# A change to a kernel

A Trainium2 kernel in raw Bass for eight cores. Each change is traced through the code before it is run; then its result is given, and at the end why.

## The kernel

This version passes the check below.

~~~python
from contextlib import ExitStack
import concourse.bass as bass
from concourse import mybir
ALU = mybir.AluOpType
ACT = mybir.ActivationFunctionType
AX = mybir.AxisListType
F32 = mybir.dt.float32
P = 128
LAYERS = 2
RANK = 2
CORES = 8
TB = 128
SB = 2
MATS = TB
BATCHES = TB // MATS
PIECES = 1
SIDE = 128
PAIRS = SIDE // SB
GROUP = 8
GROUPS = SIDE // GROUP
GROUP_PAIRS = GROUP // SB
STEP = 32
STEP_GROUPS = STEP // GROUP
STEP_PAIRS = STEP // SB
ROUNDS = SIDE // STEP
SLOTS = 3
RINGS = 2
K_SLOTS = 8
FIRSTS = RANK + 1
DEPTHS = {"dve": 4, "pool": 3}
WARMUPS = 28
PARTS = 2
LAG = 3
AHEAD = 3
LENT = 59
PHASES = (("k", 0), ("q", 0), ("q", 1), ("k", 1))
def build(nc, x, base, q_factors, k_factors, out):
    STRIPS, HALVES = x.shape[:2]
    M = base.shape[2]
    FACTORS = FIRSTS + RANK * M
    E = P // M
    BLOCKS = STRIPS // PAIRS
    PIECE = SIDE // E
    PIECE_PAIRS = PIECE // SB
    TILES = [(h, bl) for h in range(HALVES) for bl in range(BLOCKS)]
    STEPS = [(tile, p, r) for tile in range(len(TILES)) for p in range(len(PHASES)) for r in range(ROUNDS)]
    K_STEPS = [step for step, (_, p, _) in enumerate(STEPS) if PHASES[p][0] == "k"]
    assert x.shape[2] == 1 and TB == SIDE and STEP == 2 * PIECE
    early, late = range(PIECE), range(PIECE, STEP)
    items = {
        "dve": [("first", early)] + [("piece", (layer, bl)) for layer, bl in ((0, 0), (1, 0), (0, 1), (1, 1))],
        "pool": [("first", late)] + [("rows", (h, layer, r, those)) for h in range(HALVES) for layer in range(LAYERS)
                                     for r in range(ROUNDS) for those in (early, late)],
    }
    def chunks_of(step):
        if step == 0:
            return [("dve", range(0, 1)), ("act", range(1, 2)), ("dve", range(2, 3)), ("act", range(3, 4))]
        tile, p, _ = STEPS[step - 1]
        if p % 2 == 0:
            return [("dve", range(0, 2)), ("dve", range(2, 4))]
        if tile < BLOCKS:
            return [("act", range(0, 3)), ("dve", range(3, 4))]
        return [("act", range(0, 2)), ("pool", range(2, 3)), ("dve", range(3, 4))]
    with ExitStack() as ctx:
        def sb(name, shape):
            return ctx.enter_context(nc.sbuf_tensor(name, shape, F32))
        def sem(name):
            return ctx.enter_context(nc.semaphore(name))
        tiles_sb = [sb(f"tile{h}", [P, PAIRS, SIDE, SB]) for h in range(2)]
        ring = sb("ring", [P, RINGS, STEP, M, E])
        q_table = sb("q_table", [P, LAYERS, ROUNDS, STEP, M])
        k_table = sb("k_table", [P, K_SLOTS, STEP, M])
        pieces = sb("pieces", [P, 2, PIECE, M])
        ident = sb("ident", [P, P])
        same_e = sb("same_e", [P, E])
        same_m = sb("same_m", [P, M])
        same_m_of_piece = sb("same_m_of_piece", [P, M])
        base_sb = sb("base_sb", [P, LAYERS, M])
        warm = sb("warm", [P, 1])
        late_factors = sb("dve_factors", [P, 2, PIECE, FACTORS])
        pool_factors = sb("pool_factors", [P, DEPTHS["pool"], PIECE, FACTORS])
        diags = {b: sb(f"{b}_diag", [P, PIECE, M]) for b in items}
        columns = nc.dram_tensor("columns", [LAYERS, BLOCKS, E, M, PIECE * M], F32).ap()
        prod = ctx.enter_context(nc.psum_tensor("prod", [P, SLOTS, GROUP, P], F32))
        mask = ctx.enter_context(nc.psum_tensor("mask", [P, E], F32))
        idle = ctx.enter_context(nc.psum_tensor("idle", [P, P], F32))
        lent = tiles_sb[1][:, LENT:, :, :].rearrange("p a t w -> p (a t w)")
        early_factors = [lent[:, i * PIECE * FACTORS:(i + 1) * PIECE * FACTORS].rearrange("p (r f) -> p r f", f=FACTORS)
                         for i in range(2)]
        factors = {"dve": early_factors + [late_factors[:, i, :, :] for i in range(2)],
                   "pool": [pool_factors[:, i, :, :] for i in range(DEPTHS["pool"])]}
        def factors_of(b, i):
            if b == "dve" and i == DEPTHS[b]:
                return 2
            return i % DEPTHS[b]
        base_loaded = sem("base_loaded")
        x_loaded = [sem(f"x_loaded{c}") for c in range(GROUPS)]
        stored = [sem(f"stored{c}") for c in range(GROUPS)]
        factors_loaded = {b: [sem(f"{b}_factors_loaded{i}") for i in range(DEPTHS[b])] for b in items}
        ident_zero = sem("ident_zero")
        ident_ready = sem("ident_ready")
        masks_ready = sem("masks_ready")
        base_ready = sem("base_ready")
        warmed = sem("warmed")
        multiplied_out = {b: sem(f"{b}_multiplied_out") for b in items}
        summed = {b: sem(f"{b}_summed") for b in items}
        built = {b: sem(f"{b}_built") for b in items}
        saved = [sem(f"saved{i}") for i in range(LAYERS * BLOCKS)]
        k_loaded = [sem(f"k_loaded{i}") for i in range(K_SLOTS)]
        filled = {b: [sem(f"{b}_filled{i}") for i in range(RINGS)] for b in ("dve", "act", "pool")}
        multiplied = sem("multiplied")
        act_evac = sem("act_evac")
        dve_evac = sem("dve_evac")
        part_multiplied = sem("part_multiplied")
        part_added = sem("part_added")
        def group(tile, p, b):
            return (tile * len(PHASES) + p) * GROUPS + b
        def evacuated(tile, p, b):
            return (act_evac, dve_evac)[p % 2], (tile * 2 + p // 2) * GROUPS + b + 1
        def filled_by(step, slot):
            b = next(b for b, slots in chunks_of(step) if slot in slots)
            before = sum(o == b for s in range(step % RINGS, step, RINGS) for o, _ in chunks_of(s))
            those = [slots for o, slots in chunks_of(step) if o == b]
            return filled[b][step % RINGS], before + next(i for i, slots in enumerate(those) if slot in slots) + 1
        def wait_spread(eng, step):
            for _, slots in chunks_of(step):
                eng.wait_ge(*filled_by(step, slots[0]))
        def built_by(b, kind, what):
            return built[b], items[b].index((kind, what)) + 1
        def k_slot(step):
            return K_STEPS.index(step) % K_SLOTS
        def k_loads(step):
            return K_STEPS.index(step) // K_SLOTS + (k_slot(step) > 0)
        def table_of(step):
            tile, p, r = STEPS[step]
            kind, layer = PHASES[p]
            return k_table[:, k_slot(step), :, :] if kind == "k" else q_table[:, layer, r, :, :]
        def factor_dmas(b, i):
            return E if items[b][i][0] == "piece" else 1
        def factors_there(b, i):
            those = [o for o in range(i + 1) if factors_of(b, o) == factors_of(b, i)]
            return factors_loaded[b][factors_of(b, i)], sum(factor_dmas(b, o) for o in those) * 16
        def make(eng, b, i):
            kind, what = items[b][i]
            count = PIECE
            sums = sum(2 if o == "rows" else 1 for o, _ in items[b][:i])
            diag, factor = diags[b][:, :, :], factors[b][factors_of(b, i)]
            first = factor[:, :, :RANK].rearrange("p r (f o) -> p r f o", o=1).broadcast_to([P, count, RANK, M])
            of_diag = factor[:, :, RANK:FIRSTS].broadcast_to([P, count, M])
            second = factor[:, :, FIRSTS:].rearrange("p r (f n) -> p r f n", f=RANK)
            same = same_m_of_piece if kind == "piece" else same_m
            if kind == "first":
                entries = k_table[:, 0, what.start:what.stop, :]
            elif kind == "piece":
                entries = pieces[:, i % 2, :, :]
            else:
                h, layer, r, those = what
                entries = q_table[:, layer, r, those.start:those.stop, :]
            eng.wait_ge(*factors_there(b, i))
            if i:
                eng.wait_ge(built[b], i)
            eng.tensor_tensor(diag, same[:, :].rearrange("p (o n) -> p o n", o=1).broadcast_to([P, count, M]),
                              of_diag, ALU.mult).then_inc(multiplied_out[b], 1)
            eng.tensor_tensor(second, second, first, ALU.mult).then_inc(multiplied_out[b], 1)
            if kind == "piece" and i > 2:
                eng.wait_ge(saved[i - 3], 16)
            if kind == "rows":
                eng.wait_ge(base_ready, 1)
                eng.wait_ge(multiplied_out[b], i * 2 + 1)
                eng.tensor_tensor(diag, diag, base_sb[:, layer, :].rearrange("p (o n) -> p o n", o=1).broadcast_to(
                    [P, count, M]), ALU.add).then_inc(summed[b], 1)
                sums += 1
                if h:
                    wait_spread(eng, STEPS.index((h * BLOCKS - 1, PHASES.index(("q", layer)), r)))
            eng.wait_ge(multiplied_out[b], i * 2 + 2)
            eng.tensor_tensor(entries, second[:, :, 0, :], second[:, :, 1, :], ALU.add).then_inc(summed[b], 1)
            eng.wait_ge(summed[b], sums + 1)
            eng.tensor_tensor(entries, entries, diag, ALU.add).then_inc(built[b], 1)
        def ready_to_spread(eng, step, slots):
            tile, p, r = STEPS[step]
            if step >= RINGS:
                before = STEPS[step - RINGS]
                eng.wait_ge(multiplied, group(*before[:2], before[2] * STEP_GROUPS + slots[-1]) + 1)
            if step == 0:
                eng.wait_ge(built["dve" if slots[-1] * GROUP < late.start else "pool"], 1)
            elif PHASES[p][0] == "k":
                eng.wait_ge(k_loaded[k_slot(step)], k_loads(step) * 32)
            else:
                those = early if slots[-1] * GROUP < late.start else late
                eng.wait_ge(*built_by("pool", "rows", (TILES[tile][0], PHASES[p][1], r, those)))
        def matrices(slots):
            return slice(slots.start * GROUP, slots.stop * GROUP)
        def spread_e(step, slots, e):
            return ring[:, step % RINGS, matrices(slots), :, e], table_of(step)[:, matrices(slots), :]
        def spread_all(step, slots, of_e):
            shape = [P, len(slots) * GROUP, M, E]
            return (ring[:, step % RINGS, matrices(slots), :, :],
                    table_of(step)[:, matrices(slots), :].rearrange("p j (n o) -> p j n o", o=1).broadcast_to(shape),
                    of_e[:, :].rearrange("p (a b e) -> p a b e", a=1, b=1).broadcast_to(shape), ALU.mult)
        def tile_of(tile, p, b):
            kind, layer = PHASES[p]
            buf = tiles_sb[(tile + 1 - layer) % 2]
            if kind == "k":
                return buf[:, b * GROUP_PAIRS:(b + 1) * GROUP_PAIRS, :, :]
            return buf[:, :, b * GROUP:(b + 1) * GROUP, :]
        def products(tile, p, b):
            v = prod[:, group(tile, p, b) % SLOTS, :, :]
            if PHASES[p][0] == "k":
                return v.rearrange("p (a w) t -> p a t w", w=SB)
            return v.rearrange("p t (a w) -> p a t w", w=SB)
        part_pairs = GROUP_PAIRS // PARTS
        def in_parts(tile, p, b):
            return group(tile, p, b) >= group(len(TILES), 0, 0) - SLOTS
        def parts_of(b):
            first = (b - (GROUPS - SLOTS)) * PARTS + 1
            return [(first + i, slice(i * part_pairs, (i + 1) * part_pairs)) for i in range(PARTS)]
        block = ctx.enter_context(nc.Block())
        def load_factors(eng, b, i):
            kind, what = items[b][i]
            before = [o for o in range(i) if factors_of(b, o) == factors_of(b, i)]
            if before:
                eng.wait_ge(built[b], before[-1] + 1)
            there, loaded = factors[b][factors_of(b, i)], factors_loaded[b][factors_of(b, i)]
            if kind == "rows":
                h, layer, r, those = what
                first = r * STEP + those.start
                eng.dma_start(there.rearrange("p r f -> p (r f)"),
                              q_factors[layer, h, 0][:, first * FACTORS:(first + PIECE) * FACTORS]
                              ).then_inc(loaded, 16)
            elif kind == "first":
                eng.dma_start(there.rearrange("p (a w) f -> p a (w f)", w=SB),
                              k_factors[0, what.start // SB:what.stop // SB, 0, :, :].rearrange("a p f -> p a f")
                              ).then_inc(loaded, 16)
            else:
                layer, bl = what
                for share in range(E):
                    first = bl * PAIRS + share * PIECE_PAIRS
                    some = k_factors[layer, first:first + PIECE_PAIRS, 0, :, :].rearrange("a (m e) f -> e m a f", e=E)
                    eng.dma_start(there[share * M:(share + 1) * M, :, :].rearrange("p (a w) f -> p a (w f)", w=SB),
                                  some[0]).then_inc(loaded, 16)
        @block.sync
        def _(sp):
            def strips(of, tile, those):
                h, bl = TILES[tile]
                first = bl * PAIRS
                return of[first + those.start:first + those.stop, h, 0, :, :, :].rearrange("a p t w -> p a t w")
            def load_x(tile, c):
                those = slice(c * GROUP_PAIRS, (c + 1) * GROUP_PAIRS)
                sp.dma_start(tiles_sb[tile % 2][:, those, :, :], strips(x, tile, those)).then_inc(x_loaded[c], 16)
            def store(tile, c):
                first = c * GROUP_PAIRS
                if not in_parts(tile, 3, c):
                    sp.wait_ge(*evacuated(tile, 3, c))
                    sp.dma_start(strips(out, tile, slice(first, first + GROUP_PAIRS)), tile_of(tile, 3, c)
                                 ).then_inc(stored[c], 16)
                    return
                for n, part in parts_of(c):
                    sp.wait_ge(part_added, n)
                    sp.dma_start(strips(out, tile, slice(first + part.start, first + part.stop)),
                                 tile_of(tile, 3, c)[:, part, :, :]).then_inc(stored[c], 16)
            def save(n):
                layer, bl = items["dve"][n + 1][1]
                sp.wait_ge(built["dve"], n + 2)
                sp.dma_start(columns[layer, bl].rearrange("e m f -> (e m) f"),
                             pieces[:, (n + 1) % 2, :, :].rearrange("p r n -> p (r n)")).then_inc(saved[n], 16)
            def load_columns(i):
                step = K_STEPS[i]
                tile, p, r = STEPS[step]
                what = PHASES[p][1], TILES[tile][1]
                if i >= K_SLOTS:
                    wait_spread(sp, K_STEPS[i - K_SLOTS])
                sp.wait_ge(saved[items["dve"].index(("piece", what)) - 1], 16)
                for half in range(STEP // PIECE):
                    some = columns[what[0], what[1], r * (STEP // PIECE) + half]
                    sp.dma_start(k_table[:, i % K_SLOTS, half * PIECE:(half + 1) * PIECE, :].rearrange("p r n -> p (r n)"),
                                 some.rearrange("m (o f) -> m o f", o=1).broadcast_to([M, E, PIECE * M])
                                 ).then_inc(k_loaded[i % K_SLOTS], 16)
            def load_first_x(c):
                if c >= AHEAD:
                    sp.wait_ge(x_loaded[c - AHEAD], 16)
                load_x(0, c)
            load_factors(sp, "dve", 0)
            load_first_x(0)
            load_factors(sp, "pool", 0)
            load_first_x(1)
            sp.dma_start(base_sb[:, :, :], base.rearrange("l p n -> p l n")).then_inc(base_loaded, 16)
            load_first_x(2)
            load_factors(sp, "pool", 1)
            load_first_x(3)
            save(0)
            load_first_x(4)
            load_columns(1)
            load_first_x(5)
            load_columns(2)
            load_factors(sp, "pool", 2)
            load_first_x(6)
            load_columns(3)
            load_first_x(7)
            for c in range(8, GROUPS):
                load_first_x(c)
                if c % 2:
                    load_factors(sp, "pool", (c + 1) // 2 - 2)
            load_factors(sp, "dve", 2)
            load_factors(sp, "dve", 3)
            for i in range(7, 1 + 2 * LAYERS * ROUNDS):
                load_factors(sp, "pool", i)
            save(1)
            for i in range(K_SLOTS // 2, K_SLOTS):
                load_columns(i)
            load_factors(sp, "dve", 4)
            save(2)
            save(3)
            for step, (tile, p, r) in enumerate(STEPS):
                if p in (1, 2):
                    i = (2 * tile + p) * ROUNDS + r
                    if K_SLOTS <= i < len(K_STEPS):
                        load_columns(i)
                if p in (1, 2) and tile % BLOCKS == BLOCKS - 1 and tile + 1 < len(TILES):
                    for half in range(2):
                        load_factors(sp, "pool", 1 + ((TILES[tile + 1][0] * LAYERS + p - 1) * ROUNDS + r) * 2 + half)
                if p == 3:
                    for c in range(r * STEP_GROUPS, (r + 1) * STEP_GROUPS):
                        if tile + 1 == len(TILES):
                            store(tile, c)
                            continue
                        sp.wait_ge(multiplied, group(tile, p, c) + 1)
                        load_x(tile + 1, c)
                        if c >= LAG:
                            store(tile, c - LAG)
                    if r == ROUNDS - 1 and tile + 1 < len(TILES):
                        for c in range(GROUPS - LAG, GROUPS):
                            store(tile, c)
            for c in range(GROUPS):
                sp.wait_ge(stored[c], (len(TILES) + (PARTS - 1) * in_parts(len(TILES) - 1, 3, c)) * 16)
        @block.gpsimd
        def _(pool):
            pool.memset(ident[:, :], 0.0).then_inc(ident_zero, 1)
            pool.wait_ge(ident_zero, 1)
            pool.affine_select(out=ident[:, :], in_=ident[:, :], compare_op=ALU.not_equal, fill=1.0,
                               base=0, pattern=[[-1, P]], channel_multiplier=1).then_inc(ident_ready, 1)
            pool.wait_ge(masks_ready, 4)
            for i in range(len(items["pool"])):
                make(pool, "pool", i)
            for step in range(1, len(STEPS)):
                for b, slots in chunks_of(step):
                    if b == "pool":
                        ready_to_spread(pool, step, slots)
                        pool.tensor_tensor(*spread_all(step, slots, same_e)).then_inc(filled["pool"][step % RINGS], 1)
        @block.vector
        def _(dve):
            def spread(step, at=None):
                for i, (b, slots) in enumerate(chunks_of(step)):
                    if b == "dve" and at in (None, i):
                        ready_to_spread(dve, step, slots)
                        dve.tensor_tensor(*spread_all(step, slots, mask)).then_inc(filled["dve"][step % RINGS], 1)
            def evacuate(tile, p, b):
                there = tile_of(tile, p, b)
                if in_parts(tile, p, b):
                    for n, part in parts_of(b):
                        dve.wait_ge(part_multiplied, n)
                        dve.tensor_tensor(there[:, part, :, :], products(tile, p, b)[:, part, :, :],
                                          there[:, part, :, :], ALU.add).then_inc(part_added, 1)
                    return
                dve.wait_ge(multiplied, group(tile, p, b) + 1)
                dve.tensor_tensor(there, products(tile, p, b), there, ALU.add).then_inc(dve_evac, 1)
            dve.wait_ge(ident_ready, 1)
            dve.tensor_reduce(same_m[:, :], ident[:, :].rearrange("p (m e) -> p m e", e=E), AX.X, ALU.add
                              ).then_inc(masks_ready, 1)
            dve.tensor_reduce(same_e[:, :], ident[:, :].rearrange("p (m e) -> p e m", e=E), AX.X, ALU.add
                              ).then_inc(masks_ready, 1)
            dve.tensor_reduce(mask[:, :], ident[:, :].rearrange("p (m e) -> p e m", e=E), AX.X, ALU.add
                              ).then_inc(masks_ready, 1)
            dve.tensor_reduce(same_m_of_piece[:, :], ident[:, :].rearrange("p (e m) -> p m e", e=E), AX.X, ALU.add
                              ).then_inc(masks_ready, 1)
            dve.wait_ge(masks_ready, 4)
            make(dve, "dve", 0)
            spread(0, at=0)
            make(dve, "dve", 1)
            spread(0, at=2)
            dve.wait_ge(base_loaded, 16)
            dve.tensor_tensor(base_sb[:, :, :], base_sb[:, :, :],
                              same_m[:, :].rearrange("p (o n) -> p o n", o=1).broadcast_to([P, LAYERS, M]),
                              ALU.add).then_inc(base_ready, 1)
            for step, (tile, p, r) in enumerate(STEPS):
                if p % 2 == 0:
                    spread(step + 1)
                    if (tile, p) == (0, 2) and r < LAYERS * BLOCKS - 1:
                        make(dve, "dve", r + 2)
                    continue
                if r == 0:
                    dve.wait_ge(*evacuated(tile, p - 1, GROUPS - 1))
                for s in range(STEP_GROUPS):
                    evacuate(tile, p, r * STEP_GROUPS + s)
                    if s == 1 and step + 1 < len(STEPS):
                        spread(step + 1)
        @block.scalar
        def _(act):
            def spread(step, at=None):
                for i, (b, slots) in enumerate(chunks_of(step)):
                    if b == "act" and at in (None, i):
                        ready_to_spread(act, step, slots)
                        for e in range(E):
                            dst, src = spread_e(step, slots, e)
                            last = act.activation(dst, src, ACT.Copy, scale=same_e[:, e:e + 1])
                        last.then_inc(filled["act"][step % RINGS], 1)
            def evacuate(tile, p, b):
                if p == 0 and tile:
                    act.wait_ge(stored[b], tile * 16)
                if group(tile, p, b) == LENT // GROUP_PAIRS:
                    act.wait_ge(built["dve"], 2)
                act.wait_ge(multiplied, group(tile, p, b) + 1)
                act.activation(tile_of(tile, p, b), products(tile, p, b), ACT.Copy).then_inc(act_evac, 1)
            load_factors(act, "dve", 1)
            act.wait_ge(masks_ready, 4)
            act.activation(warm[:, :], same_e[:, :1], ACT.Copy).then_inc(warmed, 1)
            act.wait_ge(warmed, 1)
            spread(0)
            for step, (tile, p, r) in enumerate(STEPS):
                if p % 2 == 0:
                    for s in range(STEP_GROUPS):
                        evacuate(tile, p, r * STEP_GROUPS + s)
                elif step + 1 < len(STEPS):
                    spread(step + 1)
        @block.tensor
        def _(pe):
            pe.wait_ge(ident_ready, 1)
            for j in range(WARMUPS):
                pe.matmul(idle[:, :], ident[:, :], ident[:, :], start=True, stop=True)
            for step, (tile, p, r) in enumerate(STEPS):
                kind, layer = PHASES[p]
                src = tiles_sb[(tile + layer) % 2]
                for s in range(STEP_GROUPS):
                    b = r * STEP_GROUPS + s
                    g = group(tile, p, b)
                    if s in [slots[0] for _, slots in chunks_of(step)]:
                        pe.wait_ge(*filled_by(step, s))
                    if g >= SLOTS:
                        pe.wait_ge(*evacuated(*divmod((g - SLOTS) // GROUPS, len(PHASES)), (g - SLOTS) % GROUPS))
                    if p == 0:
                        pe.wait_ge(x_loaded[b], tile * 16 + 16)
                    if p == 2:
                        pe.wait_ge(*evacuated(tile, 1, b))
                    for j in range(GROUP):
                        at = b * GROUP + j
                        cols = src[:, at // SB, :, at % SB] if kind == "k" else src[:, :, at, :]
                        last = pe.matmul(prod[:, g % SLOTS, j, :], ring[:, step % RINGS, s * GROUP + j, :, :].rearrange(
                            "p n e -> p (n e)"), cols, start=True, stop=True)
                        if in_parts(tile, p, b) and (j + 1) % (part_pairs * SB) == 0:
                            last.then_inc(part_multiplied, 1)
                    if not in_parts(tile, p, b):
                        last.then_inc(multiplied, 1)
def kernel(**inputs):
    import numpy as np
    import concourse.bacc as bacc
    from concourse.bass_utils import run_bass_kernel_spmd
    _, M, T, S = inputs["x"].shape
    E = P // M
    HALVES = T // E // TB
    STRIPS = S // CORES // SB
    arrays = [{} for _ in range(CORES)]
    nc = bacc.Bacc("TRN2", target_bir_lowering=False, num_devices=1)
    def dram(name, every):
        for core, a in enumerate(every):
            arrays[core][name] = a
        return nc.dram_tensor(name, every[0].shape, F32, kind="ExternalInput").ap()
    def layers(part):
        return np.stack([np.asarray(inputs[f"L{l}_conv_{part}"]) for l in range(LAYERS)]).squeeze()
    def own(a):
        return [np.ascontiguousarray(c) for c in a]
    xs = np.asarray(inputs["x"]).reshape(M, E, HALVES, BATCHES, MATS, CORES, STRIPS, SB)
    x = dram("x_tiles", own(xs.transpose(5, 6, 2, 3, 0, 1, 4, 7).reshape(CORES, STRIPS, HALVES, BATCHES, P, MATS, SB)))
    base = dram("base", [np.repeat(layers("w"), E, axis=1)] * CORES)
    def factors(kind):
        first = np.concatenate([layers(kind + "w1"), layers(kind + "dd")[:, :, None]], axis=2)
        second = layers(kind + "w2")
        first = first.transpose(3, 0, 1, 2)
        second = np.broadcast_to(second.reshape(1, *second.shape[:2], RANK * M), (*first.shape[:3], RANK * M))
        return np.concatenate([first, second], axis=3)
    q = factors("q").reshape(M, LAYERS, E, HALVES, PIECES, -1).transpose(1, 3, 4, 0, 2, 5)
    q_factors = dram("q_factors", [np.ascontiguousarray(q).reshape(LAYERS, HALVES, PIECES, P, -1)] * CORES)
    k = factors("k").reshape(M, LAYERS, CORES, STRIPS, PIECES, -1).transpose(2, 1, 3, 4, 0, 5)
    k_factors = dram("k_factors", own(np.repeat(k, E, axis=4)))
    out = nc.dram_tensor("out_tiles", x.shape, F32, kind="ExternalOutput").ap()
    build(nc, x, base, q_factors, k_factors, out)
    r = run_bass_kernel_spmd(nc, arrays, core_ids=list(range(CORES)))
    ys = np.stack([r.results[c]["out_tiles"] for c in range(CORES)])
    ys = ys.reshape(CORES, STRIPS, HALVES, BATCHES, M, E, MATS, SB).transpose(4, 5, 2, 3, 6, 0, 1, 7)
    return np.ascontiguousarray(ys).reshape(1, M, T, S)
~~~

## The check

Each version is built for the chip and then run in the instruction-level simulator with its race detector on. The run must end, and the outputs must be finite and agree with the reference within bounds. A version can fail by a data race, a semaphore race, a deadlock, NaN or inf, wrong values, a read of memory that it has not written, or a refusal by the build. The simulator fills memory that was never written with NaN and refuses most reads of bytes that still belong to an earlier tile. The race detector takes semaphore waits and drains, with what follows from them, as order. Queue order serves between TensorE's matmuls and transposes, except in the row-tile case below; on another engine it does not order a compute instruction's write after an earlier compute instruction's read, whatever the distance. It also counts as data races, when nothing orders them, two engines on one PSUM bank and 32-partition quadrant, reads included; two matmuls from different row tiles of one tiling mode into one bank and quadrant; and two Pool instructions in which different Q7 cores both read or both write the same 16 partitions, the cores being counted from each operand's start partition. A wait on an engine's compute instruction covers its earlier compute instructions. Most reads of SBUF or PSUM bytes last written under another tensor's name are refused, padding included.

## Change 1, to the kernel above

~~~diff
--- before.py
+++ after.py
@@ -27,12 +27,12 @@
 RINGS = 2
 K_SLOTS = 8
 FIRSTS = RANK + 1
-DEPTHS = {"dve": 4, "pool": 3}
-WARMUPS = 28
+DEPTHS = {"dve": 3, "pool": 3}
+WARMUPS = 20
 PARTS = 2
 LAG = 3
 AHEAD = 3
-LENT = 59
+LENT = 57
 PHASES = (("k", 0), ("q", 0), ("q", 1), ("k", 1))
 def build(nc, x, base, q_factors, k_factors, out):
     STRIPS, HALVES = x.shape[:2]
@@ -48,13 +48,14 @@
     assert x.shape[2] == 1 and TB == SIDE and STEP == 2 * PIECE
     early, late = range(PIECE), range(PIECE, STEP)
     items = {
-        "dve": [("first", early)] + [("piece", (layer, bl)) for layer, bl in ((0, 0), (1, 0), (0, 1), (1, 1))],
-        "pool": [("first", late)] + [("rows", (h, layer, r, those)) for h in range(HALVES) for layer in range(LAYERS)
-                                     for r in range(ROUNDS) for those in (early, late)],
+        "dve": [("piece", (layer, bl)) for layer, bl in ((0, 0), (1, 0), (0, 1), (1, 1))],
+        "pool": [("rows", (h, layer, r, those)) for h in range(HALVES) for layer in range(LAYERS)
+                 for r in range(ROUNDS) for those in (early, late)],
     }
+    SENT_STEPS = 2
     def chunks_of(step):
         if step == 0:
-            return [("dve", range(0, 1)), ("act", range(1, 2)), ("dve", range(2, 3)), ("act", range(3, 4))]
+            return [("dve", range(slot, slot + 1)) for slot in range(STEP_GROUPS)]
         tile, p, _ = STEPS[step - 1]
         if p % 2 == 0:
             return [("dve", range(0, 2)), ("dve", range(2, 4))]
@@ -83,16 +84,18 @@
         columns = nc.dram_tensor("columns", [LAYERS, BLOCKS, E, M, PIECE * M], F32).ap()
         prod = ctx.enter_context(nc.psum_tensor("prod", [P, SLOTS, GROUP, P], F32))
         mask = ctx.enter_context(nc.psum_tensor("mask", [P, E], F32))
-        idle = ctx.enter_context(nc.psum_tensor("idle", [P, P], F32))
+        idle = ctx.enter_context(nc.psum_tensor("idle", [P, PIECE * M], F32))
         lent = tiles_sb[1][:, LENT:, :, :].rearrange("p a t w -> p (a t w)")
-        early_factors = [lent[:, i * PIECE * FACTORS:(i + 1) * PIECE * FACTORS].rearrange("p (r f) -> p r f", f=FACTORS)
-                         for i in range(2)]
-        factors = {"dve": early_factors + [late_factors[:, i, :, :] for i in range(2)],
+        to_all = lent[:, :E * P]
+        first_factors = lent[:, E * P:E * P + PIECE * FACTORS].rearrange("p (r f) -> p r f", f=FACTORS)
+        factors = {"dve": [first_factors] + [late_factors[:, i, :, :] for i in range(2)],
                    "pool": [pool_factors[:, i, :, :] for i in range(DEPTHS["pool"])]}
         def factors_of(b, i):
-            if b == "dve" and i == DEPTHS[b]:
-                return 2
-            return i % DEPTHS[b]
+            return 1 if b == "dve" and i == DEPTHS[b] else i % DEPTHS[b]
+        third = prod[:, SLOTS - 1, :, :].rearrange("p j t -> p (j t)")
+        half_table, bank = PIECE * M, GROUP * P // 2
+        sent_to = [idle[:, :half_table], third[:, :half_table],
+                   third[:, bank:bank + half_table], third[:, bank + half_table:bank + 2 * half_table]]
         base_loaded = sem("base_loaded")
         x_loaded = [sem(f"x_loaded{c}") for c in range(GROUPS)]
         stored = [sem(f"stored{c}") for c in range(GROUPS)]
@@ -102,6 +105,9 @@
         masks_ready = sem("masks_ready")
         base_ready = sem("base_ready")
         warmed = sem("warmed")
+        to_all_ready = sem("to_all_ready")
+        sent = sem("sent")
+        sent_copied = sem("sent_copied")
         multiplied_out = {b: sem(f"{b}_multiplied_out") for b in items}
         summed = {b: sem(f"{b}_summed") for b in items}
         built = {b: sem(f"{b}_built") for b in items}
@@ -130,7 +136,7 @@
         def k_slot(step):
             return K_STEPS.index(step) % K_SLOTS
         def k_loads(step):
-            return K_STEPS.index(step) // K_SLOTS + (k_slot(step) > 0)
+            return K_STEPS.index(step) // K_SLOTS + (k_slot(step) >= SENT_STEPS)
         def table_of(step):
             tile, p, r = STEPS[step]
             kind, layer = PHASES[p]
@@ -143,15 +149,13 @@
         def make(eng, b, i):
             kind, what = items[b][i]
             count = PIECE
-            sums = sum(2 if o == "rows" else 1 for o, _ in items[b][:i])
+            sums = i * (2 if kind == "rows" else 1)
             diag, factor = diags[b][:, :, :], factors[b][factors_of(b, i)]
             first = factor[:, :, :RANK].rearrange("p r (f o) -> p r f o", o=1).broadcast_to([P, count, RANK, M])
             of_diag = factor[:, :, RANK:FIRSTS].broadcast_to([P, count, M])
             second = factor[:, :, FIRSTS:].rearrange("p r (f n) -> p r f n", f=RANK)
             same = same_m_of_piece if kind == "piece" else same_m
-            if kind == "first":
-                entries = k_table[:, 0, what.start:what.stop, :]
-            elif kind == "piece":
+            if kind == "piece":
                 entries = pieces[:, i % 2, :, :]
             else:
                 h, layer, r, those = what
@@ -162,8 +166,9 @@
             eng.tensor_tensor(diag, same[:, :].rearrange("p (o n) -> p o n", o=1).broadcast_to([P, count, M]),
                               of_diag, ALU.mult).then_inc(multiplied_out[b], 1)
             eng.tensor_tensor(second, second, first, ALU.mult).then_inc(multiplied_out[b], 1)
-            if kind == "piece" and i > 2:
-                eng.wait_ge(saved[i - 3], 16)
+            if kind == "piece" and i >= 2:
+                eng.wait_ge(saved[i - 2], 16)
+                eng.wait_ge(sent, SENT_STEPS * 2)
             if kind == "rows":
                 eng.wait_ge(base_ready, 1)
                 eng.wait_ge(multiplied_out[b], i * 2 + 1)
@@ -182,7 +187,9 @@
                 before = STEPS[step - RINGS]
                 eng.wait_ge(multiplied, group(*before[:2], before[2] * STEP_GROUPS + slots[-1]) + 1)
             if step == 0:
-                eng.wait_ge(built["dve" if slots[-1] * GROUP < late.start else "pool"], 1)
+                eng.wait_ge(sent, slots[-1] * GROUP // PIECE + 1)
+            elif step < SENT_STEPS:
+                eng.wait_ge(sent_copied, step)
             elif PHASES[p][0] == "k":
                 eng.wait_ge(k_loaded[k_slot(step)], k_loads(step) * 32)
             else:
@@ -193,9 +200,14 @@
         def spread_e(step, slots, e):
             return ring[:, step % RINGS, matrices(slots), :, e], table_of(step)[:, matrices(slots), :]
         def spread_all(step, slots, of_e):
-            shape = [P, len(slots) * GROUP, M, E]
-            return (ring[:, step % RINGS, matrices(slots), :, :],
-                    table_of(step)[:, matrices(slots), :].rearrange("p j (n o) -> p j n o", o=1).broadcast_to(shape),
+            shape, those = [P, len(slots) * GROUP, M, E], matrices(slots)
+            table = table_of(step)[:, those, :]
+            if step == 0:
+                half = those.start // PIECE
+                table = sent_to[half].rearrange("p (r n) -> p r n", n=M)[:, those.start - half * PIECE:
+                                                                        those.stop - half * PIECE, :]
+            return (ring[:, step % RINGS, those, :, :],
+                    table.rearrange("p j (n o) -> p j n o", o=1).broadcast_to(shape),
                     of_e[:, :].rearrange("p (a b e) -> p a b e", a=1, b=1).broadcast_to(shape), ALU.mult)
         def tile_of(tile, p, b):
             kind, layer = PHASES[p]
@@ -215,7 +227,7 @@
             first = (b - (GROUPS - SLOTS)) * PARTS + 1
             return [(first + i, slice(i * part_pairs, (i + 1) * part_pairs)) for i in range(PARTS)]
         block = ctx.enter_context(nc.Block())
-        def load_factors(eng, b, i):
+        def load_factors(eng, b, i, shares=range(E)):
             kind, what = items[b][i]
             before = [o for o in range(i) if factors_of(b, o) == factors_of(b, i)]
             if before:
@@ -227,13 +239,9 @@
                 eng.dma_start(there.rearrange("p r f -> p (r f)"),
                               q_factors[layer, h, 0][:, first * FACTORS:(first + PIECE) * FACTORS]
                               ).then_inc(loaded, 16)
-            elif kind == "first":
-                eng.dma_start(there.rearrange("p (a w) f -> p a (w f)", w=SB),
-                              k_factors[0, what.start // SB:what.stop // SB, 0, :, :].rearrange("a p f -> p a f")
-                              ).then_inc(loaded, 16)
             else:
                 layer, bl = what
-                for share in range(E):
+                for share in shares:
                     first = bl * PAIRS + share * PIECE_PAIRS
                     some = k_factors[layer, first:first + PIECE_PAIRS, 0, :, :].rearrange("a (m e) f -> e m a f", e=E)
                     eng.dma_start(there[share * M:(share + 1) * M, :, :].rearrange("p (a w) f -> p a (w f)", w=SB),
@@ -259,17 +267,17 @@
                     sp.dma_start(strips(out, tile, slice(first + part.start, first + part.stop)),
                                  tile_of(tile, 3, c)[:, part, :, :]).then_inc(stored[c], 16)
             def save(n):
-                layer, bl = items["dve"][n + 1][1]
-                sp.wait_ge(built["dve"], n + 2)
+                layer, bl = items["dve"][n][1]
+                sp.wait_ge(built["dve"], n + 1)
                 sp.dma_start(columns[layer, bl].rearrange("e m f -> (e m) f"),
-                             pieces[:, (n + 1) % 2, :, :].rearrange("p r n -> p (r n)")).then_inc(saved[n], 16)
+                             pieces[:, n % 2, :, :].rearrange("p r n -> p (r n)")).then_inc(saved[n], 16)
             def load_columns(i):
                 step = K_STEPS[i]
                 tile, p, r = STEPS[step]
                 what = PHASES[p][1], TILES[tile][1]
                 if i >= K_SLOTS:
                     wait_spread(sp, K_STEPS[i - K_SLOTS])
-                sp.wait_ge(saved[items["dve"].index(("piece", what)) - 1], 16)
+                sp.wait_ge(saved[items["dve"].index(("piece", what))], 16)
                 for half in range(STEP // PIECE):
                     some = columns[what[0], what[1], r * (STEP // PIECE) + half]
                     sp.dma_start(k_table[:, i % K_SLOTS, half * PIECE:(half + 1) * PIECE, :].rearrange("p r n -> p (r n)"),
@@ -279,35 +287,30 @@
                 if c >= AHEAD:
                     sp.wait_ge(x_loaded[c - AHEAD], 16)
                 load_x(0, c)
-            load_factors(sp, "dve", 0)
-            load_first_x(0)
+            load_factors(sp, "dve", 0, range(E // 2))
+            for c in range(3):
+                load_first_x(c)
             load_factors(sp, "pool", 0)
-            load_first_x(1)
             sp.dma_start(base_sb[:, :, :], base.rearrange("l p n -> p l n")).then_inc(base_loaded, 16)
-            load_first_x(2)
+            save(0)
+            load_first_x(3)
+            load_first_x(4)
+            load_columns(2)
+            load_first_x(5)
+            load_columns(3)
             load_factors(sp, "pool", 1)
-            load_first_x(3)
-            save(0)
-            load_first_x(4)
-            load_columns(1)
-            load_first_x(5)
-            load_columns(2)
-            load_factors(sp, "pool", 2)
-            load_first_x(6)
-            load_columns(3)
-            load_first_x(7)
-            for c in range(8, GROUPS):
+            for c in range(6, GROUPS):
                 load_first_x(c)
                 if c % 2:
-                    load_factors(sp, "pool", (c + 1) // 2 - 2)
+                    load_factors(sp, "pool", (c - 3) // 2)
+            load_factors(sp, "dve", 1)
             load_factors(sp, "dve", 2)
-            load_factors(sp, "dve", 3)
-            for i in range(7, 1 + 2 * LAYERS * ROUNDS):
+            for i in range(7, 2 * LAYERS * ROUNDS):
                 load_factors(sp, "pool", i)
             save(1)
             for i in range(K_SLOTS // 2, K_SLOTS):
                 load_columns(i)
-            load_factors(sp, "dve", 4)
+            load_factors(sp, "dve", 3)
             save(2)
             save(3)
             for step, (tile, p, r) in enumerate(STEPS):
@@ -317,7 +320,7 @@
                         load_columns(i)
                 if p in (1, 2) and tile % BLOCKS == BLOCKS - 1 and tile + 1 < len(TILES):
                     for half in range(2):
-                        load_factors(sp, "pool", 1 + ((TILES[tile + 1][0] * LAYERS + p - 1) * ROUNDS + r) * 2 + half)
+                        load_factors(sp, "pool", ((TILES[tile + 1][0] * LAYERS + p - 1) * ROUNDS + r) * 2 + half)
                 if p == 3:
                     for c in range(r * STEP_GROUPS, (r + 1) * STEP_GROUPS):
                         if tile + 1 == len(TILES):
@@ -348,11 +351,11 @@
                         pool.tensor_tensor(*spread_all(step, slots, same_e)).then_inc(filled["pool"][step % RINGS], 1)
         @block.vector
         def _(dve):
-            def spread(step, at=None):
-                for i, (b, slots) in enumerate(chunks_of(step)):
-                    if b == "dve" and at in (None, i):
+            def spread(step):
+                for b, slots in chunks_of(step):
+                    if b == "dve":
                         ready_to_spread(dve, step, slots)
-                        dve.tensor_tensor(*spread_all(step, slots, mask)).then_inc(filled["dve"][step % RINGS], 1)
+                        dve.tensor_tensor(*spread_all(step, slots, mask if step else same_e)).then_inc(filled["dve"][step % RINGS], 1)
             def evacuate(tile, p, b):
                 there = tile_of(tile, p, b)
                 if in_parts(tile, p, b):
@@ -373,10 +376,11 @@
             dve.tensor_reduce(same_m_of_piece[:, :], ident[:, :].rearrange("p (e m) -> p m e", e=E), AX.X, ALU.add
                               ).then_inc(masks_ready, 1)
             dve.wait_ge(masks_ready, 4)
+            dve.tensor_copy(to_all.rearrange("p (s e) -> p s e", e=E),
+                            ident[:, :].rearrange("p (s o) -> p s o", o=1).broadcast_to([P, P, E])
+                            ).then_inc(to_all_ready, 1)
             make(dve, "dve", 0)
-            spread(0, at=0)
-            make(dve, "dve", 1)
-            spread(0, at=2)
+            spread(0)
             dve.wait_ge(base_loaded, 16)
             dve.tensor_tensor(base_sb[:, :, :], base_sb[:, :, :],
                               same_m[:, :].rearrange("p (o n) -> p o n", o=1).broadcast_to([P, LAYERS, M]),
@@ -385,7 +389,7 @@
                 if p % 2 == 0:
                     spread(step + 1)
                     if (tile, p) == (0, 2) and r < LAYERS * BLOCKS - 1:
-                        make(dve, "dve", r + 2)
+                        make(dve, "dve", r + 1)
                     continue
                 if r == 0:
                     dve.wait_ge(*evacuated(tile, p - 1, GROUPS - 1))
@@ -395,9 +399,9 @@
                         spread(step + 1)
         @block.scalar
         def _(act):
-            def spread(step, at=None):
-                for i, (b, slots) in enumerate(chunks_of(step)):
-                    if b == "act" and at in (None, i):
+            def spread(step):
+                for b, slots in chunks_of(step):
+                    if b == "act":
                         ready_to_spread(act, step, slots)
                         for e in range(E):
                             dst, src = spread_e(step, slots, e)
@@ -407,14 +411,17 @@
                 if p == 0 and tile:
                     act.wait_ge(stored[b], tile * 16)
                 if group(tile, p, b) == LENT // GROUP_PAIRS:
-                    act.wait_ge(built["dve"], 2)
+                    act.wait_ge(built["dve"], 1)
+                    act.wait_ge(sent, SENT_STEPS * 2)
                 act.wait_ge(multiplied, group(tile, p, b) + 1)
                 act.activation(tile_of(tile, p, b), products(tile, p, b), ACT.Copy).then_inc(act_evac, 1)
-            load_factors(act, "dve", 1)
+            load_factors(act, "dve", 0, range(E // 2, E))
             act.wait_ge(masks_ready, 4)
             act.activation(warm[:, :], same_e[:, :1], ACT.Copy).then_inc(warmed, 1)
             act.wait_ge(warmed, 1)
-            spread(0)
+            act.wait_ge(sent, SENT_STEPS * 2)
+            act.activation(k_table[:, 1, :, :].rearrange("p r n -> p (r n)"), third[:, bank:bank + 2 * half_table], ACT.Copy
+                           ).then_inc(sent_copied, 1)
             for step, (tile, p, r) in enumerate(STEPS):
                 if p % 2 == 0:
                     for s in range(STEP_GROUPS):
@@ -425,7 +432,17 @@
         def _(pe):
             pe.wait_ge(ident_ready, 1)
             for j in range(WARMUPS):
-                pe.matmul(idle[:, :], ident[:, :], ident[:, :], start=True, stop=True)
+                pe.matmul(idle[:, :P], ident[:, :], ident[:, :], start=True, stop=True)
+            def send(step):
+                if step == 0:
+                    pe.wait_ge(to_all_ready, 1)
+                    pe.wait_ge(*built_by("dve", "piece", (0, 0)))
+                for half in range(2):
+                    share = step * 2 + half
+                    pe.matmul(sent_to[share], to_all[:, share * P:(share + 1) * P],
+                              pieces[:, 0, :, :].rearrange("p r n -> p (r n)"),
+                              start=True, stop=True).then_inc(sent, 1)
+            send(0)
             for step, (tile, p, r) in enumerate(STEPS):
                 kind, layer = PHASES[p]
                 src = tiles_sb[(tile + layer) % 2]
@@ -440,6 +457,11 @@
                         pe.wait_ge(x_loaded[b], tile * 16 + 16)
                     if p == 2:
                         pe.wait_ge(*evacuated(tile, 1, b))
+                    if g == 1:
+                        send(1)
+                    if g == SLOTS - 1:
+                        pe.wait_ge(*filled_by(0, STEP_GROUPS - 1))
+                        pe.wait_ge(sent_copied, 1)
                     for j in range(GROUP):
                         at = b * GROUP + j
                         cols = src[:, at // SB, :, at % SB] if kind == "k" else src[:, :, at, :]
~~~

### Trace

1. The hunks, in diff order.
- Constants: `DEPTHS["dve"]` 4 to 3, `WARMUPS` 28 to 20, `LENT` 59 to 57.
- `items`: both "first" entries go, and all indices shift by one. Step 0 becomes four `dve` chunks.
- `idle` grows to `[P, PIECE*M]`. `to_all`, `first_factors`, `third` and `sent_to` are views. Semaphores `to_all_ready`, `sent` and `sent_copied` are new.
- `k_loads`, `sums`, the piece waits in `make`, `ready_to_spread` and `spread_all` change.
- `load_factors` takes `shares`; `save` and the SP order are re-indexed.
- DVE adds a `tensor_copy`. ACT loads half the shares and copies PSUM to `k_table[:, 1]`. PE adds `send`.

2. Sizes. `STEP == 2 * PIECE` gives PIECE=16, E=8, M=16, FACTORS=35. The four dve pieces fit BLOCKS=2. The lent area is 7 pairs x 256 = 1792 floats. `to_all` uses 0..1023 and `first_factors` 1024..1583, so they fit and are disjoint. No SBUF tensor changes size. In PSUM, `prod` takes 12 KiB (six banks), `mask` 32 bytes and `idle` 1 KiB, which leaves room for separate banks. The warm-ups already ran unordered against the DVE write of `mask` under a detector that counts shared banks, so those two lie in separate banks. `idle` at 1 KiB still fits one.

3. Are the sent values right? `to_all[p, s*8+e] = ident[p, s]`. Columns share*128..share*128+127 have s = share*16 + j//8. By the Trainium skill's "TensorE: Matmul & The Clock Gate", the product is `lhsT.T @ rhs`, so partition j receives `pieces` row share*16 + j//8. The DRAM path writes rows as `(e m)` and broadcasts row m over E partitions, which is the same map with share = r*2+half. Step 0 takes shares 0 and 1, step 1 takes 2 and 3. ACT copies 512 contiguous floats, share 2 then 3, matching `p r n` of 32 x 16. The values agree.

4. Legality. `sent_to` is `idle` 0..255, `third` 0..255 (bank 4), and `third` 512..767 and 768..1023 (both bank 5). Each output is 1 KiB within one bank, with N=256. Shares 2 and 3 both start in bank 5; the skill's "PSUM — Partial Sum Buffer" says `first_mm` clears bits and not data, and neither accumulates further. Does the step 0 spread take two PSUM inputs, of which that page says the second reads as zeros? `mask if step else same_e` puts the second in SBUF. Later steps read an SBUF table and `mask`. That closes.

5. First reads of the new bytes. PE waits `to_all_ready` 1 and `built["dve"]` 1 before `send(0)`. DVE waits `masks_ready` 4, hence `ident` is complete too. `first_factors` gets shares 0..3 from SP and 4..7 from ACT, all on one semaphore. `factors_there` waits 8*16=128, the sum of every increment, so no subset can meet it. DVE slots 0,1 wait `sent` 1 and read `idle`; slots 2,3 wait `sent` 2 and read bank 4 with rows 0:8 and 8:16. Only PE increments `sent`, in order.

6. PSUM banks over time. After `send(0)`, g=0 writes banks 0,1. At g=1 PE writes bank 5 and then banks 2,3, while DVE may read bank 4. ACT reads bank 5 after `sent` 4. Could g=2 hit a reader in banks 4,5? Before its matmuls stand `pe.wait_ge(*filled_by(0, 3))`, with value 4 on `dve_filled0`, and `sent_copied` 1. Both readers are finished. The warm-ups precede share 0 on PE, and nothing writes `idle` afterwards.

7. Reuse of the lent bytes. Tile 0 phase 0 evacuates to `tiles_sb[1]`, group b covering pairs 4b..4b+3. Pair 57 lies in b=14, and 57//4=14. ACT there waits `built["dve"]` 1 and `sent` 4: DVE has finished with the factors and PE has read all of `to_all`. Group 15 follows those waits on ACT. Closed.

8. `pieces` reuse. Items 0..3 use buffers 0,1,0,1. Item 2 waits `saved[0]` and `sent` 4, so both the DMA and the PE readers of buffer 0 are done. Item 3 waits `saved[1]`. Factor buffers are 0,1,2,1; the load for item 3 waits `built` 2, which covers item 1. `sums` is i for pieces and 2i for rows, with the `summed` wait at i+1 or 2i+2: correct for each uniform list.

9. `k_table` counts. For i=0,1 there is no DMA load. Step 1 waits `sent_copied` 1, written by ACT. Steps 2,3 give 0+1, waiting 32. For i=8,9, 8//8+0=1 gives 32, the first DMA into those slots. For i=10, 1+1 gives 64. The DMAs for 8 and 9 wait for the spreads of steps 0 and 1; the latter already waited for ACT's copy. `k_table[:, 0]` is not read at step 0, because `sent_to` replaces that view.

10. Start-up cycles? ACT issues its shares before any wait. DVE makes piece 0, PE sends 0 and 1, and DVE fills step 0. PE runs g=0, then passes `x_loaded[1]` (one of three unblocked x loads) and sends 2 and 3; ACT copies. DVE then needs `base_loaded`, which SP issues before `save(0)`, and `sent_copied`. ACT's early wait for `sent` 4 needs no ACT work, since step 0 is now entirely DVE's. `save(0)` needs only piece 0.

11. Later SP order. Pool loads are 0, 1, then (c-3)//2 for c=7,9,11,13,15, giving 2..6, then 7..15. The load of 3 waits pool item 0, which needs `base_ready`, issued by DVE after `spread(0)`. At tile 1 the loop gives ((1*2+0)*4+0)*2=16 up to 31, contiguous with 15. dve loads 1 and 2 precede `save(1)`, which needs make(1) at (0,2), r=0. dve load 3 precedes `save(2)`; make(3) runs at r=2 and has its factors. `save(2)` and `save(3)` wait 3 and 4. No cycle appears.

12. Weighing. The riskiest new access is PSUM slot 2 serving as a mailbox before group 2 overwrites it; the waits on step 0's last fill and on `sent_copied` close it. The lent identity copy is closed by the group 14 waits. No fault was found in values, counts or order, so the forecast is that the version passes.

Verdict before the run: it passes the check (chance of passing: 91 in 100).

### Result

The version passed the check.

## Why change 1 passed

A near version failed with a data race:

~~~text
PsumBankConflict: PSUM bank conflict (core 0): DVE READ(idle) and the earlier PE WRITE(idle) both use PSUM bank 7, partitions 0-31, and nothing orders them: the earlier instruction is PE instruction #22 and engine DVE is only synchronized with PE instructions through #21.
Prior Instruction I-2265 :  PE Matmult out=[dt.float32@idle_set+256:[[512, 128], [1, 256]]] in=[dt.float32@pieces_set:[[512, 128], [1, 256]], dt.float32@tile1_set+14720:[[16384, 128], [1, 128]]] start_tensor_calc=True stop_tensor_calc=True tile_size=(128, 128) tile_position=(0, 0)  update:S[sent]++1
[cut]
~~~

From that version to this one (the hunks that bear on the fault; 2 others are left out):

~~~diff
--- before.py
+++ after.py
@@ -85,5 +85,5 @@
         prod = ctx.enter_context(nc.psum_tensor("prod", [P, SLOTS, GROUP, P], F32))
         mask = ctx.enter_context(nc.psum_tensor("mask", [P, E], F32))
-        idle = ctx.enter_context(nc.psum_tensor("idle", [P, STEP * M], F32))
+        idle = ctx.enter_context(nc.psum_tensor("idle", [P, PIECE * M], F32))
         lent = tiles_sb[1][:, LENT:, :, :].rearrange("p a t w -> p (a t w)")
         to_all = lent[:, :E * P]
@@ -93,5 +93,8 @@
         def factors_of(b, i):
             return 1 if b == "dve" and i == DEPTHS[b] else i % DEPTHS[b]
-        sent_to = [idle[:, :], prod[:, SLOTS - 1, :GROUP // 2, :].rearrange("p j t -> p (j t)")]
+        third = prod[:, SLOTS - 1, :, :].rearrange("p j t -> p (j t)")
+        half_table, bank = PIECE * M, GROUP * P // 2
+        sent_to = [idle[:, :half_table], third[:, :half_table],
+                   third[:, bank:bank + half_table], third[:, bank + half_table:bank + 2 * half_table]]
         base_loaded = sem("base_loaded")
         x_loaded = [sem(f"x_loaded{c}") for c in range(GROUPS)]
@@ -200,7 +201,12 @@
             return ring[:, step % RINGS, matrices(slots), :, e], table_of(step)[:, matrices(slots), :]
         def spread_all(step, slots, of_e):
-            shape = [P, len(slots) * GROUP, M, E]
-            return (ring[:, step % RINGS, matrices(slots), :, :],
-                    table_of(step)[:, matrices(slots), :].rearrange("p j (n o) -> p j n o", o=1).broadcast_to(shape),
+            shape, those = [P, len(slots) * GROUP, M, E], matrices(slots)
+            table = table_of(step)[:, those, :]
+            if step == 0:
+                half = those.start // PIECE
+                table = sent_to[half].rearrange("p (r n) -> p r n", n=M)[:, those.start - half * PIECE:
+                                                                        those.stop - half * PIECE, :]
+            return (ring[:, step % RINGS, those, :, :],
+                    table.rearrange("p j (n o) -> p j n o", o=1).broadcast_to(shape),
                     of_e[:, :].rearrange("p (a b e) -> p a b e", a=1, b=1).broadcast_to(shape), ALU.mult)
         def tile_of(tile, p, b):
@@ -434,6 +440,6 @@
                 for half in range(2):
                     share = step * 2 + half
-                    pe.matmul(sent_to[step][:, half * PIECE * M:(half + 1) * PIECE * M],
-                              to_all[:, share * P:(share + 1) * P], pieces[:, 0, :, :].rearrange("p r n -> p (r n)"),
+                    pe.matmul(sent_to[share], to_all[:, share * P:(share + 1) * P],
+                              pieces[:, 0, :, :].rearrange("p r n -> p (r n)"),
                               start=True, stop=True).then_inc(sent, 1)
             send(0)
@@ -455,4 +461,5 @@
                         send(1)
                     if g == SLOTS - 1:
+                        pe.wait_ge(*filled_by(0, STEP_GROUPS - 1))
                         pe.wait_ge(sent_copied, 1)
                     for j in range(GROUP):
~~~

The easiest place to break is share 1. DVE starts slots 0 and 1 of step 0 at `sent` 1 and reads share 0 in `idle`, while PE may still be writing share 1.

`sent_to = [idle[:, :half_table], third[:, :half_table],` puts share 1 in bank 4 of slot 2, so the two never meet in a bank. DVE reads bank 4 only at `sent` 2. Shares 2 and 3 go to bank 5, which only ACT reads, after `sent` 4.

The near version had `idle` as `[P, STEP * M]`, 512 floats or one whole bank, and wrote share 1 with `pe.matmul(sent_to[step][:, half * PIECE * M:(half + 1) * PIECE * M],`. Its message fits: the write `idle_set+256` is PE instruction #22 (20 warm-ups, share 0 as #21, share 1 as #22), and DVE was synchronized only through #21. Disjoint columns do not help. The message and the Trainium skill's "PSUM — Partial Sum Buffer" state the same rule: bank and quadrant count, not address. That page measured such pairs as real errors on trn2.

Using bank 4 creates a new reader ahead of group 2, and `pe.wait_ge(*filled_by(0, STEP_GROUPS - 1))` holds PE until DVE's fourth fill. Without it, a conflict there is likely (not run).

The trace in hindsight. The forecast was right. Steps 4 to 6 decide it: they place share 0 in `idle`, share 1 in bank 4 and shares 2 and 3 in bank 5, and find the fill count of 4 before group 2. They print the facts that separate share 1's write from DVE's read of share 0, but never set that pair side by side. Step 12 ranks only the later overwrite of slot 2 as riskiest, so the near version's fault is closed by implication. M=16 is inferred in step 2, and the message's pitch of 512 for `pieces_set` agrees with it. BLOCKS=2 rests on shapes not printed. The pass settles for the checker the start-up order of step 10 and the reuse of lent bytes in step 7.

To carry over. When PE signals each part of a PSUM result so that another engine can start early, place the parts by bank: the next part's write must not share a bank and quadrant with the part being read. Then check that each borrowed bank's last reader is waited for before PE overwrites it.
